# A change to a kernel

A Trainium2 kernel in Tile for eight cores. Each change is traced through the code before it is run; then its result is given, and at the end why.

## The inputs

From the reference program:

~~~python
kernel_name = 'mk_adaln_d1_jaxref_r8_2129ae'
~~~

The reference program's inputs, by name, type and shape, before any split over the cores:

~~~text
L0_attn_x: bfloat16 [32, 256, 128]
L0_attn_conv_w: bfloat16 [4, 1, 128]
L0_attn_conv_b: bfloat16 [128]
L0_attn_Wp: bfloat16 [128, 128]
L0_attn_bp: bfloat16 [128]
L0_attn_Ws: bfloat16 [128, 64]
L0_attn_bs: bfloat16 [64]
L0_attn_A_log: bfloat16 [64]
L0_attn_dt_log: bfloat16 [64]
L0_attn_Wo: bfloat16 [64, 128]
L0_attn_bo: bfloat16 [128]
L0_ffn_Wr: bfloat16 [128, 64]
L0_ffn_br: bfloat16 [64]
L0_ffn_Wup: bfloat16 [64, 128, 32]
L0_ffn_bup: bfloat16 [64, 32]
L0_ffn_Wgate: bfloat16 [64, 128, 32]
L0_ffn_bgate: bfloat16 [64, 32]
L0_ffn_Wdown: bfloat16 [64, 32, 128]
L0_ffn_bdown: bfloat16 [64, 128]
L0_c: bfloat16 [32, 128]
L0_wmod: bfloat16 [128, 768]
~~~

## The kernel

This version passes the check below.

~~~python
from contextlib import ExitStack
import numpy as np
import concourse.bass as bass
from concourse import mybir
from concourse.libnrt import PhysicalAddress
from concourse.replica_groups import get_dma_mask_from_physical, logical_to_physical_core_id
F32 = mybir.dt.float32
BF = mybir.dt.bfloat16
I32 = mybir.dt.int32
AF = mybir.ActivationFunctionType
OP = mybir.AluOpType
AX = mybir.AxisListType
ET = mybir.EngineType
GRID = [-2.2, -1.5, -0.8, -0.5, -0.2, -0.13, -0.075, -0.048,
        -0.015, 0.019, 0.063, 0.2, 0.3, 0.46, 1.0, 1.9]
K = len(GRID)
KV, KP = 9, 1
GROUPS = [list(range(8))]
HALVED = 14
DIRECT = (2, 5, 8, 10)
LNEXP = "natural_log_exp_and_others"
SILU = "silu_and_others"
def input_shard_spec():
    eight = ("core_a", "core_b", "hbm")
    return {"L0_attn_x": (eight, None, None), "L0_c": (eight, None)}
def kernel(tc, ins, outs):
    nc = tc.nc
    V, S, G, T = nc.vector, nc.scalar, nc.gpsimd, nc.tensor
    out = outs[0]
    x = ins["L0_attn_x"]
    with tc.sbuf_pool(name="w", bufs=1) as wp, tc.sbuf_pool(name="rot", bufs=3) as rot, \
            ExitStack() as stack, tc.tile_pool(name="dr", bufs=1, space=bass.MemoryType.DRAM) as dr, \
            tc.manual_schedule(engines={ET.PE, ET.Activation, ET.DVE, ET.Pool, ET.SP}):
        def sb(name, shape, dt=F32):
            return wp.tile(shape, dt, name=name)
        psa = tc.psum_pool(name="psa", bufs=1)
        pools = [psa.__enter__()]
        def bank(name, n=512, dt=F32, tag="a", bufs=7):
            return pools[0].tile([128, n], dt, name=name, tag=tag, bufs=bufs)
        def big(name, x=False):
            if x:
                return pools[2].tile([128, 2, 512], F32, name=name, tag="bigx", bufs=1)
            return pools[1].tile([128, 2, 512], F32, name=name, tag="big", bufs=2)
        def one(name):
            return pools[3].tile([128, 512], F32, name=name, tag="one", bufs=2)
        def small(name, n=512, dt=F32):
            return pools[1].tile([128, n], dt, name=name, tag="sm", bufs=2) if len(pools) > 1 else bank(name, n, dt)
        def row(name):
            return ins[name].rearrange("(o n) -> o n", o=1)
        class Gather:
            def __init__(self, dst):
                self.dst = dst
                self.ctx = tc.collective(replica_groups=GROUPS, shared_outs=[dst], sems=1)
                self.cc = self.ctx.__enter__()
                self.n = 0
            def send(self, dst, src):
                self.cc.remote_dma_broadcast_einops(dst, src, remote_sem=self.cc.sems[0], repeat="R p f -> S p R f")
                self.n += 16
            def wait(self):
                self.cc.wait_inc(self.cc.sems[0], self.n, acquire=[self.dst])
                self.ctx.__exit__(None, None, None)
        y, a = nc.sync, nc.scalar
        rowsA = sb("rowsA", [16, 128], BF)
        V.memset(rowsA[:], 0.0)
        epst = sb("epst", [128, 1])
        V.memset(epst[:], 1e-5)
        xs = sb("xs", [128, 4, 2, 128], BF)
        rowsB = sb("rowsB", [32, 128], BF)
        rowsC = sb("rowsC", [4, 128], BF)
        wmod = sb("wmod", [128, 768], BF)
        wpj = sb("wpj", [128, 2, 64], BF)
        ws = sb("ws", [128, 64], BF)
        wo2 = sb("wo2", [128, 128], BF)
        wr = sb("wr", [128, 64], BF)
        br1 = sb("br1", [1, 64], BF)
        bob = sb("bob", [1, 128], BF)
        bdn = sb("bdn", [128, 128], BF)
        wup = sb("wup", [128, 16, 4, 32], BF)
        wgt = sb("wgt", [128, 16, 4, 32], BF)
        wdn = sb("wdn", [128, 16, 128], BF)
        for half, eng in ((0, y), (1, a)):
            eng.dma_start(out=xs[:, 2 * half:2 * half + 2].rearrange("p b j d -> p b (j d)"),
                          in_=x[2 * half:2 * half + 2].rearrange("b (p j) d -> p b (j d)", j=2))
        a.dma_start(out=rowsC[:], in_=ins["L0_c"][:, :])
        S.preload_act_table_set(LNEXP)
        y.dma_start(out=wmod[:], in_=ins["L0_wmod"][:, :])
        y.dma_start(out=rowsA[0:4, :], in_=ins["L0_attn_conv_w"].rearrange("k o d -> (k o) d"))
        y.dma_start(out=rowsA[4:5, :], in_=row("L0_attn_conv_b"))
        y.dma_start(out=rowsA[5:7, 0:64], in_=ins["L0_attn_bp"].rearrange("(c n) -> c n", c=2))
        y.dma_start(out=rowsA[7:8, 0:64], in_=row("L0_attn_bs"))
        y.dma_start(out=rowsA[8:9, 0:64], in_=row("L0_attn_A_log"))
        y.dma_start(out=rowsA[9:10, 0:64], in_=row("L0_attn_dt_log"))
        y.dma_start(out=wpj[:], in_=ins["L0_attn_Wp"].rearrange("d (c n) -> d c n", c=2))
        y.dma_start(out=ws[:], in_=ins["L0_attn_Ws"][:, :])
        y.dma_start(out=wo2[0:64, :], in_=ins["L0_attn_Wo"][:, :])
        y.dma_start(out=wo2[64:128, :], in_=ins["L0_attn_Wo"][:, :])
        y.dma_start(out=bob[:], in_=row("L0_attn_bo"))
        y.dma_start(out=br1[:], in_=row("L0_ffn_br"))
        y.dma_start(out=wr[:], in_=ins["L0_ffn_Wr"][:, :])
        y.dma_start(out=rowsB[0:16, :].rearrange("g (e h) -> g e h", e=4), in_=ins["L0_ffn_bup"].rearrange("(e g) h -> g e h", e=4))
        y.dma_start(out=rowsB[16:32, :].rearrange("g (e h) -> g e h", e=4), in_=ins["L0_ffn_bgate"].rearrange("(e g) h -> g e h", e=4))
        for e in range(4):
            sl = slice(e * 16, e * 16 + 16)
            y.dma_start(out=wup[:, :, e, :], in_=ins["L0_ffn_Wup"][sl].rearrange("g d h -> d g h"))
            y.dma_start(out=wgt[:, :, e, :], in_=ins["L0_ffn_Wgate"][sl].rearrange("g d h -> d g h"))
        for e in range(4):
            y.dma_start(out=wdn[e * 32:e * 32 + 32], in_=ins["L0_ffn_Wdown"][e * 16:e * 16 + 16].rearrange("g h d -> h g d"))
        for h in range(2):
            y.dma_start(out=bdn[h * 64:h * 64 + 64, :], in_=ins["L0_ffn_bdown"][:, :])
        iot = sb("iot", [128, 128], I32)
        G.iota(iot[:], [[1, 128]], base=128, channel_multiplier=-1)
        ones1 = sb("ones1", [1, 512], BF)
        G.memset(ones1[:], 1.0)
        warm = sb("warm", [128, 512], BF)
        G.memset(warm[:], 0.0)
        hT = sb("hT", [128, 4, 260], BF)
        G.memset(hT[:, :, 0:3], 0.0)
        addc = sb("addc", [128, 24])
        G.memset(addc[:], 0.0)
        G.memset(addc[:, 4:8], 1.0)
        G.memset(addc[:, 12:16], 1.0)
        onesf = sb("onesf", [128, 128])
        G.memset(onesf[:], 1.0)
        identb = sb("identb", [128, 128], BF)
        V.tensor_scalar(identb[:], iot[:], 128.0, None, OP.is_equal)
        m64 = sb("m64", [128, 128], I32)
        V.tensor_single_scalar(m64[:], iot[:], 63, OP.bitwise_and)
        hsum = sb("hsum", [128, 128], F32)
        V.tensor_scalar(hsum[:], m64[:], 0.0, None, OP.is_equal)
        identf = sb("identf", [128, 128], F32)
        V.tensor_scalar(identf[:], iot[:], 128.0, None, OP.is_equal)
        def ln_stats(mv, st, src):
            for i in range(4):
                V.bn_stats(st[:, i, :], src(i))
            for i in range(4):
                V.bn_aggr(mv[:, i, :], st[:, i, :])
        def ln_rs(rs, mv):
            S.activation(rs[:], mv[:, :, 1], AF.Ln, bias=epst[:, 0:1])
            S.activation(rs[:], rs[:], AF.Exp, scale=-0.5)
        def ln_nm(nm, mv, rs):
            V.scalar_tensor_tensor(nm[:], mv[:, :, 0], -1.0, rs[:], OP.mult, OP.mult)
        L = {}
        for n, k in (("a", 8), ("b0", 4), ("b1", 4)):
            L[n] = (sb("mv" + n, [128, k, 2]), sb("st" + n, [128, k, 6]), sb("rs" + n, [128, k]), sb("nm" + n, [128, k]))
        wps = bank("wps", tag="heat", bufs=1)
        def heat(n):
            for i in range(n):
                T.matmul(wps[:], lhsT=warm[:, 0:128], rhs=warm[:], start=True, stop=True)
        def bn(mv, st, src):
            for i in range(4):
                V.bn_stats(st[:, i, :], src(i))
        def aggr(mv, st):
            for i in range(4):
                V.bn_aggr(mv[:, i, :], st[:, i, :])
        mv, st, rs, nm = L["a"]
        heat(5)
        cpc = small("cpc", 4, BF)
        T.transpose(cpc[:, 0:4], rowsC[:], identb[0:4, 0:4])
        cT = sb("cT", [128, 4])
        sil = sb("sil", [128, 4])
        for i in range(8):
            V.bn_stats(st[:, i, :], xs[:, i // 2, i % 2, :])
            if i == 6:
                V.tensor_copy(cT[:], cpc[:, 0:4])
        S.activation(sil[:], cT[:], AF.Exp, scale=-1.0)
        for i in range(8):
            V.bn_aggr(mv[:, i, :], st[:, i, :])
        ln_rs(rs, mv)
        V.tensor_scalar(sil[:], sil[:], 1.0, None, OP.add)
        V.reciprocal(sil[:], sil[:])
        V.tensor_tensor(sil[:], sil[:], cT[:], OP.mult)
        ln_nm(nm, mv, rs)
        wmf = sb("wmf", [128, 768])
        for i in range(3):
            G.tensor_copy(wmf[:, i * 256:i * 256 + 256], wmod[:, i * 256:i * 256 + 256])
        mps = small("mps", 24)
        order = (0, 1, 3, 4, 2, 5)
        def modmm(js):
            for j in js:
                q = order[j]
                T.matmul(mps[:, 4 * j:4 * j + 4], lhsT=wmf[:, q * 128:(q + 1) * 128], rhs=sil[:], start=True, stop=True)
        heat(4)
        modmm((0, 1))
        modc = sb("modc", [128, 24])
        xh = sb("xh", [128, 8, 128], BF)
        ptA = [bank(f"ptA{i}", 512, BF) for i in range(2)]
        def norm(eng, dst, src, rs, nm, i):
            if eng is S:
                S.activation(dst, src, AF.Identity, scale=rs[:, i:i + 1], bias=nm[:, i:i + 1])
            else:
                eng.tensor_scalar(dst, src, rs[:, i:i + 1], nm[:, i:i + 1], OP.mult, OP.add)
        for i in range(8):
            norm((V, S, V, G)[i % 4], xh[:, i, :], xs[:, i // 2, i % 2, :], rs, nm, i)
        V.tensor_tensor(modc[:, 0:8], mps[:, 0:8], addc[:, 0:8], OP.add)
        def tA(i):
            b = i // 2
            T.transpose(ptA[b % 2][:, (b // 2) * 256 + (i % 2) * 128:(b // 2) * 256 + (i % 2) * 128 + 128],
                        xh[:, i, :], identb[:])
        heat(1)
        for i in range(4):
            tA(i)
        heat(1)
        cpa = small("cpa", 16, BF)
        T.transpose(cpa[:, 0:16], rowsA[:], identb[0:16, 0:16])
        for i in range(4, 8):
            tA(i)
        mpg = small("mpg", 16)
        def modmm2(js):
            for j in js:
                T.matmul(mpg[:, 4 * j - 8:4 * j - 4], lhsT=wmf[:, order[j] * 128:(order[j] + 1) * 128], rhs=sil[:], start=True, stop=True)
        modmm2((4, 5))
        cols = sb("cols", [128, 16])
        V.tensor_copy(cols[:], cpa[:, 0:16])
        wpk = sb("wpk", [128, 4, 2, 64], BF)
        cbcol = sb("cbcol", [128, 1], BF)
        for k in (0, 1):
            G.tensor_scalar(wpk[:, k], wpj[:], cols[:, k:k + 1], 0.0, OP.mult, OP.add)
        V.tensor_copy(cbcol[:], cols[:, 4:5])
        for k in (2, 3):
            V.tensor_scalar(wpk[:, k], wpj[:], cols[:, k:k + 1], None, OP.mult)
        for b in range(4):
            src = ptA[b % 2][:, (b // 2) * 256:(b // 2) * 256 + 256].rearrange("d (j p) -> d p j", j=2)
            dst = hT[:, b, 3:259].rearrange("d (p j) -> d p j", j=2)
            if b % 2 == 0:
                S.activation(dst, src, AF.Identity, scale=modc[:, 4 + b:5 + b], bias=modc[:, b:b + 1])
            else:
                V.tensor_scalar(dst, src, modc[:, 4 + b:5 + b], modc[:, b:b + 1], OP.mult, OP.add)
        S.preload_act_table_set("softplus")
        gcl = sb("gcl", [128, 8])
        gtm = sb("gtm", [128, 8])
        pB = [small("pB"), small("pC")]
        pU = small("pU")
        def proj(dst, w, k0, kn):
            for half in range(2):
                for k in range(kn):
                    T.matmul(dst[half * 64:half * 64 + 64], lhsT=w(k),
                             rhs=hT[:, 2 * half:2 * half + 2, k0 + k:k0 + k + 256],
                             start=(k == 0), stop=(k == kn - 1))
        bps = small("bps", 7)
        T.matmul(bps[:, 0:5], lhsT=hsum[:], rhs=cols[:, 5:10], start=True, stop=True)
        for c in range(2):
            for half in range(2):
                T.matmul(bps[half * 64:half * 64 + 64, 5 + c:6 + c], lhsT=wpj[:, c, :], rhs=cbcol[:], start=True, stop=True)
        heat(1)
        proj(pB[0][:], lambda k: wpk[:, k, 0, :], 0, 4)
        proj(pU[:], lambda k: ws[:], 3, 1)
        V.tensor_copy(modc[:, 16:24], mpg[:, 8:16])
        vec = sb("vec", [128, 7])
        V.tensor_copy(vec[:], bps[:, 0:7])
        V.tensor_scalar(gtm[:], modc[:, 16:24], 0.0, 2.0, OP.is_ge, OP.mult)
        V.scalar_tensor_tensor(gcl[:], modc[:, 16:24], -1.0, modc[:, 16:24], OP.mult, OP.max)
        bcv = sb("bcv", [128, 2])
        V.tensor_tensor(bcv[:], vec[:, 5:7], vec[:, 0:2], OP.add)
        V.tensor_scalar(gcl[:], gcl[:], 0.25, None, OP.max)
        V.scalar_tensor_tensor(gcl[:], gtm[:], -1.0, gcl[:], OP.add, OP.mult)
        dg = sb("dg", [128, 4, 128])
        for b in range(4):
            (G if b < 2 else V).tensor_scalar(dg[:, b, :], identf[:], gcl[:, b:b + 1], 0.0, OP.mult, OP.add)
        gps = small("gps")
        for b in range(4):
            T.matmul(gps[:, b * 128:(b + 1) * 128], lhsT=onesf[:], rhs=dg[:, b, :], start=True, stop=True)
        proj(pB[1][:], lambda k: wpk[:, k, 1, :], 0, 4)
        modmm2((2, 3))
        spl = sb("spl", [128, 2])
        S.activation(spl[:], vec[:, 3:5], AF.Softplus)
        dec = sb("dec", [128, 1])
        V.tensor_tensor(dec[:], spl[:, 0:1], spl[:, 1:2], OP.mult)
        V.tensor_scalar(dec[:], dec[:], -1.0, 1.0, OP.mult, OP.add)
        d0 = rot.tile([128, 512], F32, name="d0", tag="tA", bufs=9)
        V.tensor_scalar(d0[:], warm[:], dec[:, 0:1], None, OP.add)
        V.memset(d0[:, 256:257], 0.0)
        spB = rot.tile([128, 512], F32, name="spB", tag="tA", bufs=9)
        S.activation(spB[:], pB[0][:], AF.Softplus, bias=bcv[:, 0:1])
        gab = sb("gab", [128, 512])
        S.preload_act_table_set(SILU)
        S.copy(gab[:], gps[:])
        d1 = rot.tile([128, 512], F32, name="d1", tag="tA", bufs=9)
        V.scalar_tensor_tensor(d1[:], pU[:], vec[:, 2:3], spB[:], OP.add, OP.mult)
        stt = rot.tile([128, 512], F32, name="stt", tag="tA", bufs=9)
        V.tensor_tensor_scan(stt[:], d0[:], d1[:], 0.0, OP.mult, OP.add)
        thC = rot.tile([128, 512], F32, name="thC", tag="tA", bufs=9)
        S.activation(thC[:], pB[1][:], AF.Tanh, bias=bcv[:, 1:2])
        S.preload_act_table_set(LNEXP)
        wob = sb("wob", [128, 2, 128], BF)
        for half in range(2):
            hs = slice(half * 64, half * 64 + 64)
            V.scalar_tensor_tensor(wob[hs], wo2[hs, :].unsqueeze(1).to_broadcast([64, 2, 128]), spl[hs, 1:2],
                                   gab[hs, half * 256:half * 256 + 256].rearrange("p (b d) -> p b d", b=2),
                                   OP.mult, OP.mult)
        gbo = sb("gbo", [1, 4, 128], BF)
        G.tensor_tensor(gbo[:], gab[0:1, :].rearrange("p (b d) -> p b d", b=4),
                        bob[:].unsqueeze(1).to_broadcast([1, 4, 128]), OP.mult)
        yT = sb("yT", [128, 512], BF)
        V.tensor_tensor(yT[:], stt[:], thC[:], OP.mult)
        V.tensor_tensor(modc[:, 8:16], mpg[:, 0:8], addc[:, 8:16], OP.add)
        cpb = small("cpb", 32, BF)
        T.transpose(cpb[:, 0:32], rowsB[:], identb[0:32, 0:32])
        bug = sb("bug", [128, 32])
        heat(3)
        pidx = sb("pidx", [128, 1], I32)
        G.iota(pidx[:], [[0, 1]], base=0, channel_multiplier=1)
        jcol = sb("jcol", [128, 1])
        G.tensor_scalar(jcol[:], pidx[:], 64.0, 1.0, OP.is_ge, OP.mult)
        sgn = sb("sgn", [128, 1])
        G.tensor_scalar(sgn[:], jcol[:], 2.0, -1.0, OP.mult, OP.add)
        dcol = sb("dcol", [128, 128])
        G.tensor_scalar(dcol[:], hsum[:], sgn[:, 0:1], 0.0, OP.mult, OP.add)
        eye2 = sb("eye2", [128, 64])
        G.tensor_copy(eye2[:], hsum[:, 0:64])
        hcol = sb("hcol", [128, 2], BF)
        G.memset(hcol[:, 0:1], 1.0)
        G.memset(hcol[:, 1:2], -0.5)
        c256 = sb("c256", [1, 16], BF)
        G.memset(c256[:], 256.0)
        gf = sb("gf", [128, K])
        for i in range(K):
            G.memset(gf[:, i:i + 1], float(np.exp(GRID[i])) / 8.0)
        grid = sb("grid", [128, K + 2])
        G.memset(grid[:, 0:1], 0.0)
        G.memset(grid[:, K + 1:K + 2], 1.0)
        cd = sb("cd", [128, 2 * K + 3])
        G.memset(cd[:, 0:1], 4096.0)
        G.memset(cd[:, K + 1:K + 2], 0.0)
        V.tensor_copy(bug[:], cpb[:, 0:32])
        iota32 = sb("iota32", [128, 32])
        G.iota(iota32[:], [[1, 32]], base=1, channel_multiplier=0, allow_small_or_imprecise_dtypes=True)
        ones64 = sb("ones64", [128, 1], BF)
        G.memset(ones64[:], 1.0)
        pa = [small(f"pa{i}") for i in range(2)]
        x2 = sb("x2", [128, 2, 512])
        for half in range(2):
            T.matmul(pa[half][:], lhsT=ones1[:, 0:128],
                     rhs=gbo[:, 2 * half:2 * half + 2, :].unsqueeze(2).to_broadcast([1, 2, 2, 128]), start=True, stop=False)
        for half in range(2):
            hs = slice(half * 64, half * 64 + 64)
            for i in range(4):
                b, j = 2 * half + i // 2, i % 2
                lhs = yT[hs, (b % 2) * 256:(b % 2) * 256 + 256].rearrange("n (p j) -> n j p", j=2)[:, j, :]
                T.matmul(pa[half][:, i * 128:(i + 1) * 128], lhsT=lhs, rhs=wob[hs, b % 2, :], start=False, stop=(i == 3))
        xh2 = sb("xh2", [128, 8, 128], BF)
        h2T = sb("h2T", [128, 8, 128], BF)
        ptB, lg = {}, {}
        esb = sb("esb", [128, 4, 2, 64])
        psm = sb("psm", [128, 4, 2, 64])
        mx = sb("mx", [128, 2, 4])
        sme = sb("sme", [128, 2, 4])
        def resid(half):
            V.tensor_tensor(x2[:, half, :], pa[half][:], xs[:, 2 * half:2 * half + 2].rearrange("p b j d -> p (b j d)"), OP.add)
        def src2(half):
            return lambda i: x2[:, half, i * 128:(i + 1) * 128]
        def norm2(half):
            mv, st, rs, nm = L[f"b{half}"]
            ln_nm(nm, mv, rs)
            for bb in range(2):
                ptB[half, bb] = small(f"ptB{half}{bb}", 256, BF)
            for i in range(4):
                s = 4 * half + i
                norm((V, S, G, V)[i], xh2[:, s, :], src2(half)(i), rs, nm, i)
                T.transpose(ptB[half, i // 2][:, (i % 2) * 128:(i % 2) * 128 + 128], xh2[:, s, :], identb[:])
        def mod2(half, bb):
            b = 2 * half + bb
            dst = h2T[:, 2 * b:2 * b + 2, :].rearrange("d j p -> d (j p)")
            src = ptB[half, bb][:]
            if bb == 1 and half == 0:
                S.activation(dst, src, AF.Identity, scale=modc[:, 12 + b:13 + b], bias=modc[:, 8 + b:9 + b])
            else:
                V.tensor_scalar(dst, src, modc[:, 12 + b:13 + b], modc[:, 8 + b:9 + b], OP.mult, OP.add)
        def bias(half):
            lg[half] = small(f"lg{half}", 256)
            T.matmul(lg[half][:], lhsT=ones1[:, 0:128], rhs=br1[:].unsqueeze(1).to_broadcast([1, 4, 64]), start=True, stop=False)
        def logits(half):
            for i in range(4):
                T.matmul(lg[half][:, i * 64:(i + 1) * 64], lhsT=h2T[:, 4 * half + i, :], rhs=wr[:], start=False, stop=(i == 3))
        def maxes(half):
            V.tensor_reduce(mx[:, half], lg[half][:].rearrange("p (k e) -> p k e", k=4), AX.X, OP.max, negate=True)
        def exps(half):
            for i in range(4):
                S.activation(esb[:, i, half, :], lg[half][:, i * 64:(i + 1) * 64], AF.Exp, bias=mx[:, half, i:i + 1],
                             accum_out=sme[:, half, i:i + 1])
        def softmax(half):
            if half:
                V.reciprocal(sme[:, half], sme[:, half])
            V.tensor_tensor(psm[:, :, half, :], esb[:, :, half, :],
                            sme[:, half].unsqueeze(2).to_broadcast([128, 4, 64]), OP.mult)
        hh = sb("hh", [128, 16, 1024], BF)
        sua = [None] * 16
        h2f = h2T[:].rearrange("d s p -> d (s p)")
        acts = []
        for i in range(HALVED):
            acts += [[(k, i, t) for t in range(2)] for k in ("s" if i in DIRECT else "sp")]
        for t in range(2):
            acts += [[(k, i, t) for k in "sp"] for i in range(HALVED, 16)]
        dves = [(i, t) for i in DIRECT for t in range(2)]
        apend, vpend, filling, gts = [], [], [], {}
        def fill(units, x=False):
            if units is not None:
                filling.append((units, big("p" + units[0][0] + str(units[0][1]), x), [0, 1], x))
            units, p, todo, x = filling[0]
            n = todo.pop(0)
            k, i, t = units[n]
            T.matmul(p[:, n], lhsT=(wup if k == "s" else wgt)[:, i].rearrange("d e h -> d (e h)"),
                     rhs=h2f[:, t * 512:(t + 1) * 512], start=True, stop=True)
            if not todo:
                filling.pop(0)
                apend.append((units, p, x))
        def v_mm():
            i, t = dves.pop(0)
            p = one(f"pv{i}{t}")
            T.matmul(p[:], lhsT=wgt[:, i].rearrange("d e h -> d (e h)"), rhs=h2f[:, t * 512:(t + 1) * 512],
                     start=True, stop=True)
            vpend.append((i, t, p))
        def act(k, i, sl, src):
            if k == "s":
                if sua[i] is None:
                    sua[i] = rot.tile([128, 1024], BF, name=f"su{i}", tag="su", bufs=10)
                S.activation(sua[i][:, sl], src, AF.Silu, bias=bug[:, i:i + 1])
            else:
                if i not in gts:
                    gts[i] = rot.tile([128, 1024], BF, name="gt", bufs=4)
                S.activation(gts[i][:, sl], src, AF.Identity, bias=bug[:, 16 + i:17 + i])
        def cut(ts):
            return slice(ts[0] * 512, ts[-1] * 512 + 512)
        def a_ev():
            units, p, x = apend.pop(0)
            if units[0][0] == units[1][0]:
                act(units[0][0], units[0][1], cut((0, 1)), p[:].rearrange("p t n -> p (t n)"))
            else:
                for n, (k, i, t) in enumerate(units):
                    act(k, i, cut((t,)), p[:, n])
            return units, x
        def v_ev():
            i, t, p = vpend.pop(0)
            V.scalar_tensor_tensor(hh[:, i, cut((t,))], p[:], bug[:, 16 + i:17 + i], sua[i][:, cut((t,))], OP.add, OP.mult)
        def p_mul(eng, i, ts):
            eng.tensor_tensor(hh[:, i, cut(ts)], gts[i][:, cut(ts)], sua[i][:, cut(ts)], OP.mult)
        DA, DV, DH, DP, LAT = 1.0, 0.667, 0.605, 2.08, 0.1
        INF = 1e9
        now = {"A": 0.0, "V": 0.0, "G": 0.0, "T": 0.0}
        lim = {"A": -INF, "V": -INF, "G": -INF, "T": -INF}
        dpe, vfrom = [0.43], [INF]
        afill, vfill, vslot, slots = [], [], [], [(0.0, False), (0.0, False), (0.0, True)]
        sdone, gdone, gtt, hdone = {}, {}, {}, {}
        hleft, dleft, fxt = [], [], {}
        started, left, hms, accs = {}, {0: 8, 1: 8}, {}, {}
        hooks, ddone = [], {}
        def run(**limits):
            lim.update(limits)
            while True:
                cand = []
                def offer(t, prio, e, dur, c, x=None):
                    t = max(t, now[e])
                    if t + (dur if e in "VG" else 0.0) < lim[e]:
                        cand.append((t, prio, e, dur, c, x))
                if apend:
                    offer(afill[0] + LAT, 0, "A", DA if apend[0][0][0][0] == apend[0][0][1][0] else 1.14, "A")
                if vpend:
                    offer(max(vfill[0], sdone[vpend[0][:2]]) + LAT, 0.3, "V", DV, "V")
                if gtt:
                    i = min(gtt)
                    n = 0.5 * len(i[1])
                    if i[0] < 13 and now["V"] < INF:
                        offer(gtt[i] + LAT, 0, "G", DP * n, "P", i)
                    late = [i for i in gtt if i[0] >= 13]
                    for i in late:
                        offer(gtt[i] + LAT, 0.6 if i[1] == (1,) else 0.2 + 0.001 * i[0], "V", DH * 0.5 * len(i[1]) + 0.03, "Q", i)
                    i = max(gtt)
                    if not late and now["V"] + DH < max(now["G"], gtt[i]) + DP and (len(gtt) > 1 or now["G"] > now["V"] + 0.5):
                        offer(gtt[i] + LAT, 0.2, "V", DH + 0.03, "Q", i)
                if now["T"] >= vfrom[0] and any(x for t, x in slots):
                    t = [t for t, x in slots if x][0]
                    slots.remove((t, True))
                    psx.__exit__(None, None, None)
                    pools.append(stack.enter_context(tc.psum_pool(name="psy", bufs=2, reuse_waits="tile")))
                    vslot.extend([t, t])
                    vfrom[0] = INF
                if dves and vslot and dves[0] in sdone:
                    offer(max(vslot[0], sdone[dves[0]] - 0.5) + LAT, 0, "T", dpe[0], "v")
                if filling:
                    offer(now["T"], 0, "T", dpe[0], "f")
                elif slots and acts:
                    offer(min(slots)[0] + LAT, 1, "T", dpe[0], "f", acts)
                rd = [(max(gdone[2 * q, h], gdone[2 * q + 1, h], fxt[h, q // 2] - LAT) + LAT, h, q) for h, q in hleft
                      if (2 * q, h) in gdone and (2 * q + 1, h) in gdone]
                if rd:
                    t, h, q = min(rd, key=lambda r: (max(r[0], now["V"]), r[1], r[2]))
                    offer(t, 0.4 + 0.4 * h, "V", DH, "H", (h, q, V))
                    if not any(i[0] < 13 for i in gtt):
                        t, h, q = max(rd, key=lambda r: (-max(r[0], now["G"]), r[1], r[2]))
                        if max(t, now["G"]) + DP < now["V"] + (len(hleft) - 1) * DH + 0.3 * len(gtt):
                            offer(t, 2, "G", DP, "H", (h, q, G))
                dd = [(hdone[x] + LAT, x) for x in dleft if x in hdone]
                if dd:
                    t, x = min(dd, key=lambda r: (max(r[0], now["T"]), r[1]))
                    offer(t, 2, "T", 2 * dpe[0], "D", x)
                if not cand:
                    return
                t, _, e, dur, c, x = min(cand, key=lambda r: r[:2])
                end = now[e] = t + dur
                if c == "A":
                    units, sx = a_ev()
                    afill.pop(0)
                    slots.append((end, sx))
                    for n, (k, i, u) in enumerate(units):
                        at = end if n or units[0][0] == units[1][0] else t + 0.57
                        if k == "s":
                            sdone[i, u] = at
                        else:
                            gtt[i, (0, 1) if units[0][0] == k else (u,)] = at
                elif c == "V":
                    u = vpend[0][:2]
                    v_ev()
                    vfill.pop(0)
                    vslot.append(end)
                    gdone[u] = end
                elif c == "v":
                    v_mm()
                    vslot.pop(0)
                    vfill.append(end)
                elif c in "PQ":
                    p_mul(G if c == "P" else V, *x)
                    del gtt[x]
                    for u in x[1]:
                        gdone[x[0], u] = end
                elif c == "f":
                    if x is not None:
                        slots.sort()
                        fill(x.pop(0), slots.pop(0)[1])
                    else:
                        fill(None)
                        afill.append(end)
                elif c == "H":
                    hm(*x)
                    hleft.remove(x[:2])
                    hdone[x[:2]] = end
                else:
                    down(*x)
                    dleft.remove(x)
                    ddone[x[0]] = end
                for f in list(hooks):
                    if f():
                        hooks.remove(f)
        def busy(e, t, dur):
            now[e] = max(now[e], t) + dur
        ev1 = sb("ev1", [128, 8, 1])
        ex1 = Gather(ev1[:])
        (mv0, st0, rs0, nm0), (mv1, st1, rs1, nm1) = L["b0"], L["b1"]
        resid(0)
        bn(mv0, st0, src2(0))
        aggr(mv0, st0)
        ln_rs(rs0, mv0)
        resid(1)
        heat(4)
        bias(0)
        norm2(0)
        bn(mv1, st1, src2(1))
        mod2(0, 1)
        mod2(0, 0)
        aggr(mv1, st1)
        ln_rs(rs1, mv1)
        logits(0)
        heat(2)
        bias(1)
        maxes(0)
        norm2(1)
        exps(0)
        mod2(1, 0)
        mod2(1, 1)
        logits(1)
        m8 = sb("m8", [128, 2, 8])
        pz = sb("pz", [128, 64])
        V.max(m8[:, 0, :], esb[:, 0, 0, :])
        V.match_replace(pz[:], m8[:, 0, :], esb[:, 0, 0, :], -1.0)
        maxes(1)
        exps(1)
        V.reciprocal(sme[:, 0], sme[:, 0])
        V.max(m8[:, 1, :], pz[:])
        p16 = sb("p16", [128, 1])
        V.tensor_tensor(p16[:], m8[:, 1, 7:8], sme[:, 0, 0:1], OP.mult)
        q1 = small("q1", 1)
        T.matmul(q1[:], lhsT=onesf[:], rhs=p16[:], start=True, stop=True)
        softmax(0)
        vl = sb("vl", [128, 1])
        V.tensor_scalar(vl[:], q1[:], 1.0 / 128.0, None, OP.mult)
        ex1.send(ev1[:], vl[:])
        ex1.wait()
        S.preload_act_table_set(SILU)
        softmax(1)
        psa.__exit__(None, None, None)
        pools.append(stack.enter_context(tc.psum_pool(name="psb", bufs=2, reuse_waits="tile")))
        psx = tc.psum_pool(name="psx", bufs=1, reuse_waits="tile")
        pools.append(psx.__enter__())
        vb = sb("vb", [128, 1])
        V.tensor_reduce(vb[:], ev1[:].rearrange("p r f -> p (r f)"), AX.X, OP.add)
        V.tensor_scalar(grid[:, 1:K + 1], gf[:], vb[:, 0:1], 0.9999999, OP.mult, OP.min)
        ev2 = sb("ev2", [128, 8, K])
        ex2 = Gather(ev2[:])
        now.update(A=34.5, V=34.9, G=35.5, T=28.8)
        run(T=31.5)
        cl = small("cl")
        src = psm[:].rearrange("p k h e -> p (k h e)")
        kinds = [V] * KV + [G] * KP + [S] * (K - KV - KP)
        for i in sorted(range(K), key=lambda i: (0.4 * i if kinds[i] is V else 1.4 * (i - KV + 1) if kinds[i] is G else 0.62 * (i - KV - KP + 1))):
            eng = kinds[i]
            mk = rot.tile([128, 4, 128], BF, name="mk" + ("S" if eng is S else "V"), tag="mk" + ("S" if eng is S else "V"), bufs=6)
            dst = mk[:].rearrange("p k m -> p (k m)")
            if eng is S:
                S.activation(dst, src, AF.Sign, bias=grid[:, i + 1:i + 2], scale=-1.0)
            else:
                eng.tensor_scalar(dst, src, grid[:, i + 1:i + 2], 1.0, OP.is_ge, OP.mult)
            for k in range(4):
                T.matmul(cl[:, i:i + 1], lhsT=mk[:, k, :], rhs=hcol[:, 1:2] if eng is S else hcol[:, 0:1],
                         start=(k == 0), stop=(k == 3 and eng is not S))
            if eng is S:
                T.matmul(cl[:, i:i + 1], lhsT=ones1[:, 0:128], rhs=c256[:, 0:1], start=False, stop=True)
        cls = sb("cls", [128, K])
        V.tensor_copy(cls[:], cl[:, 0:K])
        ex2.send(ev2[:], cls[:])
        ex2.wait()
        now["T"] = 35.0
        pp = small("pp", 512)
        for k in range(4):
            T.transpose(pp[:, k * 128:(k + 1) * 128], psm[:, k].rearrange("p h e -> p (h e)"), identf[:])
        now["T"] = 35.9
        P = sb("P", [128, 512])
        ptot = sb("ptot", [128, 1])
        V.tensor_scalar(P[:], pp[:], 1.0, None, OP.mult, OP.add, accum_out=ptot[:])
        N1 = K + 1
        dvg = sb("dvg", [128, N1])
        V.tensor_tensor(dvg[:], grid[:, 1:N1 + 1], grid[:, 0:N1], OP.subtract)
        run(A=38.5, T=36.85, G=40.0)
        csx = cd[:, 0:K + 2]
        V.tensor_reduce(csx[:, 1:K + 1], ev2[:].rearrange("p r f -> p f r"), AX.X, OP.add)
        V.scalar_tensor_tensor(cd[:, K + 2:2 * K + 3], csx[:, 0:N1], 2.0 ** -11, csx[:, 1:N1 + 1], OP.add, OP.subtract)
        q3 = small("q3", 4 * N1 + 2)
        T.matmul(q3[:, 0:2 * N1 + 1], lhsT=onesf[:], rhs=cd[:], start=True, stop=True)
        T.matmul(q3[:, 2 * N1 + 1:4 * N1 + 2], lhsT=hsum[:], rhs=cd[:], start=True, stop=True)
        ctv, dct = q3[:, 0:N1], q3[:, N1 + 1:2 * N1 + 1]
        cev, dce = q3[:, 2 * N1 + 1:3 * N1 + 1], q3[:, 3 * N1 + 2:4 * N1 + 2]
        ev3 = sb("ev3", [128, 8, 2, 10])
        ex3 = Gather(ev3[:])
        now["T"] = 38.1
        run(A=39.9, T=40.3, G=42.2)
        rct = sb("rct", [128, N1])
        V.reciprocal(rct[:], dct)
        ft = sb("ft", [128, N1])
        V.scalar_tensor_tensor(ft[:], ctv, -131072.0, rct[:], OP.add, OP.mult)
        rce = sb("rce", [128, N1])
        V.reciprocal(rce[:], dce)
        V.tensor_scalar(ft[:], ft[:], 0.0, 1.0, OP.max, OP.min)
        cv = sb("cv", [128, 1])
        V.scalar_tensor_tensor(ft[:], ft[:], 1.0, dce, OP.mult, OP.mult, accum_out=cv[:])
        k0 = sb("k0", [128, 1])
        V.tensor_scalar(k0[:], cv[:], -1.0 / 64.0, 127.5 + 8388608.0, OP.mult, OP.add)
        V.tensor_scalar(k0[:], k0[:], 8388608.0, 64.0, OP.subtract, OP.mult)
        ca = sb("ca", [128, N1])
        V.tensor_scalar(ca[:], cev, k0[:, 0:1], None, OP.subtract)
        fu = sb("fu", [128, 2, N1])
        V.scalar_tensor_tensor(fu[:, 0, :], ca[:], 16.0, rce[:], OP.add, OP.mult)
        V.scalar_tensor_tensor(fu[:, 1, :], ca[:], -48.0, rce[:], OP.add, OP.mult)
        V.tensor_scalar(fu[:], fu[:], 0.0, 1.0, OP.max, OP.min)
        u2 = sb("u2", [128, 2])
        for j in range(2):
            V.scalar_tensor_tensor(fu[:, j, :], fu[:, j, :], 1.0, dvg[:], OP.mult, OP.mult, accum_out=u2[:, j:j + 1])
        q5 = small("q5", 1)
        T.matmul(q5[:], lhsT=onesf[:], rhs=k0[:], start=True, stop=True)
        now["A"] = 41.9
        now["T"] = 40.9
        ls = sb("ls", [128, 2, 10])
        for j in range(2):
            mk = rot.tile([128, 512], F32, name="mk", bufs=2)
            V.scalar_tensor_tensor(mk[:], P[:], u2[:, j:j + 1], P[:], OP.is_lt, OP.mult, accum_out=ls[:, j, 9:10])
            V.max(ls[:, j, 0:8], mk[:])
            scr = rot.tile([128, 512], BF, name="scrA", bufs=2)
            S.activation(scr[:], P[:], AF.Sign, bias=u2[:, j:j + 1], scale=-1.0, accum_out=ls[:, j, 8:9])
            V.tensor_tensor(ls[:, j, 9:10], ptot[:], ls[:, j, 9:10], OP.subtract)
        for j in range(2):
            for h in range(2):
                ex3.send(ev3[j * 64:j * 64 + 64, :, h, :], ls[h * 64:h * 64 + 64, j, :])
        ex3.wait()
        sumF = sb("sumF", [128, 1])
        V.tensor_scalar(sumF[:], q5[:], 1.0 / 128.0, None, OP.mult)
        kj = sb("kj", [128, 1])
        V.scalar_tensor_tensor(kj[:], jcol[:], 64.0, k0[:], OP.mult, OP.add)
        now["V"] = 43.4
        busy("G", 43.8, 0.2)
        run(A=47.5, T=47.2, G=50.0, V=44.8)
        ev3f = ev3[:].rearrange("p r h f -> p (r h) f")
        srt = sb("srt", [128, 32])
        cand = sb("cand", [128, 16, 8])
        V.max(srt[:, 0:8], ev3f[:, :, 0:8])
        V.match_replace(cand[:], srt[:, 0:8], ev3f[:, :, 0:8], -1.0)
        agg = sb("agg", [128, 2])
        V.tensor_reduce(agg[:], ev3f[:, :, 8:10].rearrange("p a f -> p f a"), AX.X, OP.add)
        V.max(srt[:, 8:16], cand[:])
        cu = sb("cu", [128, 1])
        V.tensor_scalar(cu[:], agg[:, 0:1], -0.5, 4096.0, OP.mult, OP.add)
        V.match_replace(cand[:], srt[:, 8:16], cand[:], -1.0)
        rr = sb("rr", [128, 1])
        V.tensor_tensor(rr[:], kj[:], cu[:], OP.subtract)
        spre = agg[:, 1:2]
        V.max(srt[:, 16:24], cand[:])
        V.tensor_scalar(rr[:], rr[:], 0.0, 32.0, OP.max, OP.min)
        dpre = sb("dpre", [128, 64])
        V.tensor_scalar(dpre[:], dcol[:, 0:64], spre, None, OP.mult)
        V.match_replace(cand[:], srt[:, 16:24], cand[:], -1.0)
        rz = sb("rz", [128, 1])
        V.tensor_scalar(rz[:], rr[:], 0.5, 2.0, OP.is_lt, OP.mult)
        V.max(srt[:, 24:32], cand[:])
        junk = sb("junk", [128, 32])
        sl32 = sb("sl32", [128, 1])
        V.scalar_tensor_tensor(junk[:], iota32[:], rr[:, 0:1], srt[:], OP.is_le, OP.mult, accum_out=sl32[:])
        junk2 = sb("junk2", [128, 32])
        tht = sb("tht", [128, 1])
        V.scalar_tensor_tensor(junk2[:], iota32[:], rr[:, 0:1], srt[:], OP.is_equal, OP.mult, accum_out=tht[:])
        sd = sb("sd", [128, 64])
        V.scalar_tensor_tensor(sd[:], dcol[:, 0:64], sl32[:, 0:1], dpre[:], OP.mult, OP.add)
        q6 = small("q6", 64)
        vfrom[0] = 48.4
        T.matmul(q6[:], lhsT=onesf[:], rhs=sd[:], start=True, stop=True)
        V.scalar_tensor_tensor(tht[:], tht[:], 1.0 - 2.0 ** -22, rz[:], OP.mult, OP.add)
        th2 = sb("th2", [128, 2])
        V.tensor_tensor(th2[:, 1:2], tht[:], jcol[:], OP.mult)
        V.tensor_tensor(th2[:, 0:1], tht[:], th2[:, 1:2], OP.subtract)
        now["T"] = 48.3
        run(A=47.9, T=47.9)
        q7 = small("q7", 2)
        T.matmul(q7[:], lhsT=hsum[:], rhs=th2[:], start=True, stop=True)
        now["T"] = 48.5
        run(A=50.0, T=50.2)
        gj = sb("gj", [128, 64])
        ng = sb("ng", [128, 1])
        gcol = sb("gcol", [128, 1])
        V.scalar_tensor_tensor(gj[:], q6[:], 1.0, eye2[:], OP.mult, OP.mult, accum_out=gcol[:])
        V.tensor_scalar(gj[:], q6[:], gcol[:, 0:1], None, OP.is_gt, OP.add, accum_out=ng[:])
        tq = sb("tq", [128, 2])
        V.tensor_copy(tq[:], q7[:, 0:2])
        V.tensor_tensor(tq[:, 1:2], tq[:, 1:2], tq[:, 0:1], OP.subtract)
        se = sb("se", [128, 1])
        V.tensor_scalar(se[:], ng[:], sumF[:, 0:1], 2048.0, OP.add, OP.is_lt)
        th = sb("th", [128, 1])
        V.scalar_tensor_tensor(th[:], se[:], tq[:, 1:2], tq[:, 0:1], OP.mult, OP.add)
        fsT = sb("fsT", [128, 512], BF)
        V.scalar_tensor_tensor(fsT[:], P[:], th[:, 0:1], P[:], OP.is_ge, OP.mult)
        fsd = dr.tile([128, 512], BF, name="fsd")
        fxa = sb("fxa", [128, 2, 16, 512], BF)
        y.dma_start(out=fsd[:], in_=fsT[:])
        for g in range(4):
            y.dma_start(out=fxa[:, 0, g, :], in_=fsT[g:49 + g:16, :].unsqueeze(1).to_broadcast([4, 32, 512]))
        for h in range(2):
            for q in range(1 - h, 4):
                sl = slice(4 * q, 4 * q + 4)
                y.dma_start(out=fxa[:, h, sl, :],
                            in_=fsd[h * 64:h * 64 + 64].rearrange("(e g) t -> e g t", e=4)[:, sl].rearrange("e g t -> e (g t)")
                            .unsqueeze(1).to_broadcast([4, 32, 2048]))
        rinv = sb("rinv", [128, 8])
        full = sb("full", [128, 4, 8, 256], BF)
        tail = tc.collective(replica_groups=GROUPS, shared_outs=[full[:]], sems=4)
        tcc = tail.__enter__()
        def phys(arm, rank):
            return logical_to_physical_core_id(arm.logical - arm.logical % 8 + rank, arm.node_id_4)
        def to_rank0(b, src):
            for arm in tc.SwitchCoreId([ET.Pool, ET.SP]):
                masks = [get_dma_mask_from_physical(phys(arm, r), phys(arm, 0)) for r in range(8)]
                rank = arm.logical % 8
                to = PhysicalAddress.from_phys(phys(arm, 0), node_id=arm.node_id_4)
                tcc.remote_dma(full[:, b, rank], src, remote_sem=tcc.sems[b], pid=to.pnc, routing_id=to.rid,
                               dma_engine_mask=masks[rank])
                if rank == 0:
                    tcc.wait_inc(tcc.sems[b], sum(bin(m).count("1") for m in masks), acquire=[full[:, b]])
                    y.dma_start(out=ov[:, :, b], in_=full[:, b])
        ov = out.rearrange("(r b) (p j) d -> p r b (j d)", b=4, j=2)
        def hm(h, q, eng):
            hms[h, q] = rot.tile([128, 2, 512], BF, name="hm", tag="tA", bufs=9)
            eng.tensor_tensor(hms[h, q][:], hh[:, 2 * q:2 * q + 2, h * 512:(h + 1) * 512], fxa[:, h, 2 * q:2 * q + 2, :], OP.mult)
        def down(h, q):
            hs = slice(h * 64, h * 64 + 64)
            if h not in started:
                started[h] = True
                accs[h] = small(f"acc{h}")
                T.matmul(accs[h][:], lhsT=bdn[hs, :], rhs=fsT[hs, :], start=True, stop=False)
            left[h] -= 1
            for t in range(2):
                T.matmul(accs[h][:], lhsT=wdn[:, 2 * q + t, :], rhs=hms[h, q][:, t], start=False, stop=(left[h] == 0 and t == 1))
        def rows(h):
            hs = slice(h * 64, h * 64 + 64)
            rsp = pools[1].tile([128, 4], F32, name=f"rsp{h}", tag="sm", bufs=2)
            for k in range(4):
                T.matmul(rsp[:, k:k + 1], lhsT=fsT[hs, k * 128:k * 128 + 128], rhs=ones64[hs, :], start=True, stop=True)
            V.tensor_scalar(rinv[:, 4 * h:4 * h + 4], rsp[:, 0:4], 1e-6, None, OP.add)
        yb, pt, ob = {}, {}, {}
        def finish_a(h):
            yb[h] = sb(f"yb{h}", [128, 512], BF)
            ob[h] = sb(f"ob{h}", [128, 512], BF)
            for bb in range(2):
                sl = slice(bb * 256, bb * 256 + 256)
                g_ = gcl[:, 4 + 2 * h + bb:5 + 2 * h + bb]
                if h and bb:
                    V.tensor_scalar(yb[h][:, sl], accs[h][:, sl], g_, None, OP.mult)
                else:
                    S.activation(yb[h][:, sl], accs[h][:, sl], AF.Identity, scale=g_)
        def finish_t(h):
            p = small(f"pt{h}", 512, BF) if h == 0 else None
            for bb in range(2):
                pt[h, bb] = p[:, bb * 256:bb * 256 + 256] if h == 0 else big(f"pt{h}{bb}")[:, 0, 0:128].bitcast(BF)
                for k in range(2):
                    T.transpose(pt[h, bb][:, k * 128:k * 128 + 128], yb[h][:, bb * 256 + k * 128:bb * 256 + k * 128 + 128], identb[:])
        def finish_b(h):
            for bb in range(2):
                for k in range(2):
                    i = 2 * bb + k
                    ks = slice(i * 128, (i + 1) * 128)
                    V.scalar_tensor_tensor(ob[h][:, ks], pt[h, bb][:, k * 128:k * 128 + 128],
                                           rinv[:, 4 * h + i:4 * h + i + 1], x2[:, h, ks], OP.mult, OP.add)
                to_rank0(2 * h + bb, ob[h][:, bb * 256:bb * 256 + 256])
        def prep():
            if now["V"] < 50.8:
                return False
            rows(0)
            rows(1)
            V.reciprocal(rinv[:], rinv[:])
            busy("V", 0.0, 0.4)
            return True
        def close_a(h):
            def f():
                if left[h] == 0:
                    finish_a(h)
                    busy("A", ddone[h] + LAT, 0.72)
                    return True
            return f
        def close_t(h):
            def f():
                if left[h] == 0 and (now["T"] >= ddone[h] + 0.95 or not dleft):
                    finish_t(h)
                    busy("T", ddone[h] + 0.95, 0.3)
                    return True
            return f
        def dleft_t(h):
            return (h, 0) not in pt
        def close_b(h):
            def f():
                if left[h] == 0 and (now["V"] >= ddone[h] + 1.4 or not hleft) and not dleft_t(h):
                    finish_b(h)
                    busy("V", ddone[h] + 1.4, 1.1)
                    return True
            return f
        hleft += [(h, q) for h in range(2) for q in range(8)]
        dleft += hleft
        fxt.update({(h, c): 52.9 + 1.59 * (4 * h + c + 1) for h in range(2) for c in range(4)})
        hooks += [prep, close_a(0), close_t(0), close_b(0), close_a(1), close_t(1), close_b(1)]
        dpe[0] = 0.27
        now["V"] = 50.2
        run(A=INF, T=INF, V=INF, G=INF)
        assert not hooks
        tail.__exit__(None, None, None)
~~~

## The check

Each version is built for the chip and then run in the instruction-level simulator with its race detector on. The run must end, and the outputs must be finite and agree with the reference within bounds. A version can fail by a data race, a semaphore race, a deadlock, NaN or inf, wrong values, a read of memory that it has not written, or a refusal by the build. The simulator fills memory that was never written with NaN and refuses most reads of bytes that still belong to an earlier tile. Tile gives a tile its slot at its first write; tiles of one tag take their slots in the order in which the code first writes them, while other ready work may be reordered; a deadlock over slots is found when the kernel is built.

## Change 1, to the kernel above

~~~diff
--- before.py
+++ after.py
@@ -16,7 +16,7 @@
 K = len(GRID)
 KV, KP = 9, 1
 GROUPS = [list(range(8))]
-HALVED = 14
+HALVED = 11
 DIRECT = (2, 5, 8, 10)
 LNEXP = "natural_log_exp_and_others"
 SILU = "silu_and_others"
~~~

### Trace

1. The single hunk changes `HALVED` from 14 to 11. It alters the list `acts`: units 11, 12 and 13 move from the full-width form `[(k, i, 0), (k, i, 1)]` to the split form `[(k, i, t) for k in "sp"]`. The places touched are the PSUM tags "big" and "bigx", the rotating SBUF tiles "su" (`bufs=10`) and "gt" (`bufs=4`), the keys of `gtt`, `sdone` and `gdone`, and the emission order on ACT, PE, DVE and Pool. No shape, semaphore or bank count is edited.

2. The list by hand. For i = 0..10, non-DIRECT i give an "s" entry and a "p" entry; 2, 5, 8 and 10 give "s" only. That is 7·2 + 4 = 18 entries. Then t=0 gives i = 11, 12, 13, 14, 15, and t=1 gives the same five, for 10 split entries. Before, it was 10·2 + 4 = 24 plus 4. Both total 28, so the PSUM fill count is unchanged.

3. Do the split entries address correctly? `fill` uses `k, i, t = units[n]` and writes `p[:, n]`; `a_ev` sees `units[0][0] != units[1][0]` and calls `act(k, i, cut((t,)), p[:, n])`. For (s,11,0) this is columns 0..511 and for (p,11,1) columns 512..1023. `gtt` gets (11,(0,)) and later (11,(1,)), and `p_mul` writes the matching half of `hh`. Every half gets its `gdone` through `for u in x[1]`. Coverage is complete.

4. Does the emission model still end? Keys 11 and 12 satisfy `i[0] < 13` and are offered to G, or to V through the `max(gtt)` rule; 13 to 15 go to V as `late`. With INF limits all are drained, so `hooks` can empty. The model tracks PSUM slots in `slots`, but no variable in it counts "gt" or "su" tiles, so it would not hold back an entry for want of an SBUF slot.

5. "su" slots. All 16 tiles are first written in order of i. Tiles 11..15 stay live until their t=1 halves are multiplied, and 2, 5, 8 and 10 until `v_ev`. That is at most 9 held for long, against 10 slots. Tile 15 can be admitted once the non-DIRECT early tiles have been consumed by Pool or DVE, which needs only earlier ACT work. This count alone is tight but not circular.

6. "gt" slots. `if i not in gts: gts[i] = rot.tile([128, 1024], BF, name="gt", bufs=4)` makes one full-width tile per i, and the t=1 half writes the same tile. Order on ACT is fixed by `acts.pop(0)`, the `filling` list finished one at a time, and `apend.pop(0)`. Hence the "p" writes come as (11,0), (12,0), (13,0), (14,0), (15,0), (11,1), (12,1), (13,1), (14,1), (15,1).

7. First trips: full tiles for 0, 1, 3, 4, 6, 7 and 9 are each written once and read by one `p_mul` over both halves, so their slots return. Middle trip: tiles 11, 12, 13 and 14 come to occupy all four slots at their t=0 writes. Last new tile: gts[15] needs a fifth slot at (p,15,0).

8. Can any of the four be given back first? Each of gts[11]..gts[14] still has an ACT write for t=1 and a multiply reading it. A tile is released only after all its accessors. The earliest release, that of gts[11], needs (p,11,1), which stands after (p,15,0) on ACT.

9. Could ACT take (p,11,1) first? The context is `tc.manual_schedule(engines={ET.PE, ET.Activation, ...})`, which names ACT, so the printed order is taken as the ACT order; the Trainium skill's PSUM page also gives ScalarE's queue as strict FIFO. Thus (p,15,0) waits for gts[11]'s release, and that release waits for an instruction behind it. The cycle is closed. With `HALVED = 14` only two split tiles, 14 and 15, were live, within four slots.

10. Remaining places: `dves` keeps its eight entries, all with i at or below 10, whose "s" units stay full width. `fxt` and the collectives do not depend on `HALVED`. No new operand or shape arises, so no refusal for a hardware rule is visible.

11. Weighing: the five live "gt" tiles over four slots block on every ACT order that follows the code, and the cycle over slots is found at build time, before any numerical or racing effect. The forecast is a deadlock at the first write of gts[15].

Verdict before the run: it deadlocks (chance of passing: 4 in 100).

### Result

The version deadlocked.

~~~text
concourse.bass_interp.DeadlockException: Deadlock detected!
Tile gt_975 (needed by I-976, InstActivation from kernel.py::420) is waiting for a slot of tag 'gt' (without tag= or offset=, a tile's tag is its name) of pool 'rot' (bufs=4); all of that tag's slots are held by gt_920, gt_933, gt_943, gt_957.
Tile ps12_986 (needed by I-987, InstMatmult from kernel.py::401) is waiting for a slot of tag 'big' of pool 'psb' (bufs=2); all of that tag's slots are held by ps11_977, ps15_965.
If the tiles on a line above must be live at the same time, raise bufs= for their tag or give some of them another tag.
Core 0, ins I-983, InstActivation from kernel.py::416 deadlocked waiting for instruction I-976, InstActivation from kernel.py::420 to start in instruction I-983
Core 0, ins I-984, InstActivation from kernel.py::420 deadlocked waiting for instruction I-983, InstActivation from kernel.py::416 to start in instruction I-984
Core 0, ins I-985, InstTensorTensor from kernel.py::435 deadlocked waiting for instruction I-976, InstActivation from kernel.py::420 to complete in instruction I-985
Core 0, ins I-989, InstTensorTensor from kernel.py::774 deadlocked waiting for instruction I-985, InstTensorTensor from kernel.py::435 to start in instruction I-989
Core 0, ins I-990, InstMatmult from kernel.py::401 deadlocked waiting for instruction I-987, InstMatmult from kernel.py::401 to start in instruction I-990
Core 0, ins I-991, InstMatmult from kernel.py::783 deadlocked waiting for instruction I-990, InstMatmult from kernel.py::401 to start in instruction I-991
Core 0, ins I-992, InstMatmult from kernel.py::783 deadlocked waiting for instruction I-991, InstMatmult from kernel.py::783 to start in instruction I-992
Core 0, ins I-994, InstTensorTensor from kernel.py::774 deadlocked waiting for instruction I-985, InstTensorTensor from kernel.py::435 to complete in instruction I-994
[cut]
~~~

## Trying a fix

Steps 6 to 9 found this fault: the message's gt_975 is gts[15], needed by I-976 at (p,15,0), and gt_920, gt_933, gt_943 and gt_957 are gts[11] to gts[14]. The big-slot line follows from the stalled ACT. A fifth home is needed; the two dead "mk" tiles offer one.

~~~diff
--- before.py
+++ after.py
@@ -417,5 +417,5 @@
             else:
                 if i not in gts:
-                    gts[i] = rot.tile([128, 1024], BF, name="gt", bufs=4)
+                    gts[i] = rot.tile([128, 1024], BF, name="gt", tag="mk" if i == 15 else "gt", bufs=2 if i == 15 else 4)
                 S.activation(gts[i][:, sl], src, AF.Identity, bias=bug[:, 16 + i:17 + i])
         def cut(ts):
@@ -668,5 +668,5 @@
         ls = sb("ls", [128, 2, 10])
         for j in range(2):
-            mk = rot.tile([128, 512], F32, name="mk", bufs=2)
+            mk = rot.tile([128, 512], F32, name="mk", tag="mk", bufs=2)
             V.scalar_tensor_tensor(mk[:], P[:], u2[:, j:j + 1], P[:], OP.is_lt, OP.mult, accum_out=ls[:, j, 9:10])
             V.max(ls[:, j, 0:8], mk[:])
~~~

Tiles 11 to 14 keep the four "gt" slots, and tile 15 takes an "mk" slot of equal size, 2048 bytes per partition, so SBUF does not grow. The two earlier "mk" tiles are written before ex3.wait(), and their readers do not depend on the late ACT work, so no new cycle forms. The message lists no blocked "su" tile. What remains is the risk of a hidden wait among the nine "tA" slots, since the model does not count them. Chance of passing: 87 in 100.

The patched version passed the check.

The run confirms that a home outside tag "gt" for `gts[15]` ends the deadlock; it was made in the simulator, not on a chip. The patch cures the fault and keeps `HALVED = 11`. It ties unit 15's gate to the readers of an earlier "mk" tile. The explicit `tag="mk"` on the older tile changes nothing, since the message says that a tile's tag is its name where neither `tag=` nor `offset=` is given. A lower `HALVED` would put at least five spanning tiles on the four "gt" slots again.

## Why change 1 failed

The rule is in the message: where the tiles that hold a tag's slots must be live at the same time, `bufs` is raised or some of them get another tag. A slot returns only after the last use of its tile, and ACT keeps the printed order under `manual_schedule`. Before the change two tiles spanned the rounds, so four slots were enough.

On a chip. The build stops while the instructions are being ordered, so no program exists and nothing reaches a chip.

The trace in hindsight. Steps 6 to 9 decided it, and the runs bear them out: the fifth first write stood ahead of the t=1 writes on ACT. Step 9's reading of `manual_schedule` was an inference, now supported by I-983 waiting for I-976 to start.

Step 5's "at most 9 held for long" holds as an upper count of the four DIRECT tiles and tiles 11 to 15. The last first write of tag "su", that of (s,15,0), stands just before I-976 on ACT, and the patched version ran to the end with `bufs=10` for that tag. Step 4 named the gap behind the fault: the emission model counts no SBUF slots, and the patched version leaves it so.

To carry over. When a loop bound lets more items be written in two separated rounds, count the tiles of each tag still open between the rounds against its `bufs`, on an engine whose order is fixed.
